# A change to a kernel

A Trainium2 kernel in raw Bass. Each change is traced through the code before it is run; then its result is given, and at the end why.

## The inputs

From the reference program:

~~~python
kernel_name = 'mk_conv_preact_d1_conv_nchw64_3bdc3f'
_drawn_inputs = setup_inputs
def setup_inputs(seed: int = 0):
    np.random.seed(seed)
    _w = jnp.asarray
    def _rec_inputs():
        import jax
        import jax.numpy as jnp
        _gk = jax.random.key(seed)
        x = -7.791e-05 + 0.5477 * jax.random.normal(jax.random.fold_in(_gk, 1), (16, 64, 256, 256), jnp.float32)
        return x
    x = _rec_inputs()
    def _L0_conv_setup():
        import jax, jax.numpy as jnp
        import numpy as np
        EPS = 0.001
        key = jax.random.key(seed)
        k1, k2 = jax.random.split(key)
        B, C, W, H = (16, 64, 256, 256)
        x = jax.random.normal(k1, (B, C, W, H), dtype=jnp.float32)
        keep = (jax.random.uniform(k2, (B, W, H)) < 0.3).astype(jnp.float32)
        x = x * keep[:, None, :, :]
        return {'x': x}
    _L0_conv_all = _L0_conv_setup()
    _L0_conv_in = {k: v for k, v in _L0_conv_all.items() if k in ()}
    del _L0_conv_all
    return {
        "x": x,
    }
def setup_inputs(seed=0):
    import zlib
    import numpy as np
    out = dict(_drawn_inputs(seed))
    spreads = {}
    factors = {}
    for name, (base, spread) in spreads.items():
        noise = np.random.default_rng([zlib.crc32(name.encode()), seed]).standard_normal(out[name].shape)
        drawn = base * np.exp(spread * noise) if base else spread * noise
        out[name] = jnp.asarray(drawn.astype(out[name].dtype))
    for name, factor in factors.items():
        out[name] = (out[name] * factor).astype(out[name].dtype)
    return out
~~~

## The kernel

This version passes the check below.

~~~python
from contextlib import ExitStack
import concourse.bass as bass
from concourse import mybir
ALU = mybir.AluOpType
ACT = mybir.ActivationFunctionType
F32 = mybir.dt.float32
BF16 = mybir.dt.bfloat16
I32 = mybir.dt.int32
AX_X = mybir.AxisListType.X
P = 128
GROUPS = 32
GN_EPS = 1e-5
BN_EPS = 1e-3
RING = 8
SPARE = 2
SUB_BLOCKS = 2
G_BUFS = 4
def norm_conv_kernel(nc: bass.Bass, x: bass.AP, out: bass.AP):
    B, C, W, H = x.shape
    HALVES = P // C
    N = W * H // HALVES
    BLOCKS = P // HALVES
    BLK = N // BLOCKS
    CHUNK = N // RING
    SUB = SUB_BLOCKS * BLK
    CHUNK_BLOCKS = CHUNK // BLK
    CHUNK_SUBS = CHUNK // SUB
    IMAGE_SUBS = N // SUB
    HALF_SUBS = IMAGE_SUBS // 2
    GROUP_P = P // GROUPS
    TILES = B * IMAGE_SUBS
    CONSTS = 9
    STORES = [B] * (RING - SPARE) + [B - 1] * SPARE + [1] * SPARE
    STATS = 6
    assert P % C == 0 and IMAGE_SUBS % G_BUFS == 0 and BLK <= 512 and CHUNK_SUBS * RING == IMAGE_SUBS and B >= 4
    x_rows = x.rearrange("b c w h -> b (c w h)").rearrange("b (p n) -> b p n", p=P)
    out_rows = out.rearrange("b c w h -> b (c w h)").rearrange("b (p n) -> b p n", p=P)
    ctx = ExitStack()
    with ctx:
        def sb(name, shape, dt=F32):
            return ctx.enter_context(nc.sbuf_tensor(name, shape, dt))
        def psum(name, shape):
            return ctx.enter_context(nc.psum_tensor(name, shape, F32))
        def sem(name):
            return ctx.enter_context(nc.semaphore(name))
        slots = sb("slots", [P, RING + SPARE, CHUNK])
        g = sb("g", [P, G_BUFS, SUB])
        nonzero = sb("nonzero", [P, B, BLK], BF16)
        stats = sb("stats", [P, RING, CHUNK_BLOCKS * STATS])
        mean_var = sb("mean_var", [P, 2])
        ch_stats = sb("ch_stats", [P, 2, B])
        ch_mean = ch_stats[:, 0, :]
        ch_var = ch_stats[:, 1, :]
        group_mean = sb("group_mean", [P, B])
        group_rstd = sb("group_rstd", [P, B])
        dev = sb("dev", [P, B])
        work_a = sb("work_a", [P, B])
        work_b = sb("work_b", [P, B])
        group_var = sb("group_var", [P, B])
        group_std = sb("group_std", [P, B])
        col = sb("col", [P, 8])
        bn_mean, bn_sum, n_max, bn_var, bn_std, bn_w, bn_inv, inv_total = (col[:, i:i + 1] for i in range(8))
        n_part = sb("n_part", [P, B])
        carrier = sb("carrier", [P, 1])[:, :]
        n_row = sb("n_row", [P, 1])[:, :]
        left_out = sb("left_out", [1, 1], I32)
        parity = sb("parity", [P, HALVES, C])
        band = sb("band", [P, 2 * P])
        group_avg = sb("group_avg", [P, P])
        chan_avg = sb("chan_avg", [P, P])
        ones = sb("ones", [P, P])
        first_x = sb("first_x", [P, B])
        first_g = sb("first_g", [P, B])
        first_m = sb("first_m", [P, B])
        first_out = sb("first_out", [P, B])
        pad = sb("pad", [P, B])
        has_pad = sb("has_pad", [P, B])
        tile_sums = sb("tile_sums", [P, 2])
        tile_acc = sb("tile_acc", [P, 1])[:, :]
        tile_x = slots[:, 0, 0:SUB]
        tile_y = slots[:, 1, 0:SUB]
        tile_c = slots[:, 2, 0:SUB]
        SPREAD_SLOT = 4
        spread = slots[:, SPREAD_SLOT, :].bitcast(BF16)[:, 0:BLOCKS * P] if CHUNK * 2 >= BLOCKS * P else \
            sb("spread", [P, BLOCKS * P], BF16)[:, :]
        pos_sum = [psum(f"pos_sum{i}", [P, BLK]) for i in range(2)]
        small_ps = psum("small_ps", [P, B])
        mask_ps = psum("mask_ps", [P, SUB_BLOCKS, 512])
        consts_ready = sem("consts_ready")
        band_ready = sem("band_ready")
        aggregated = sem("aggregated")
        kept = sem("kept")
        loaded = [sem(f"loaded{s}") for s in range(RING + SPARE)]
        stored = [sem(f"stored{s}") for s in range(RING + SPARE)]
        chunk_summed = sem("chunk_summed")
        dve_step = sem("dve_step")
        small_in = sem("small_in")
        small_out = sem("small_out")
        sqrt_in = sem("sqrt_in")
        sqrt_out = sem("sqrt_out")
        g_ready = sem("g_ready")
        g_summed = sem("g_summed")
        out_ready = sem("out_ready")
        mask_done = sem("mask_done")
        flag_ready = sem("flag_ready")
        spread_ready = sem("spread_ready")
        first_loaded = sem("first_loaded")
        first_mask = sem("first_mask")
        first_done = sem("first_done")
        first_stored = sem("first_stored")
        tile_loaded = sem("tile_loaded")
        tile_mask = sem("tile_mask")
        tile_step = sem("tile_step")
        tile_used = sem("tile_used")
        tile_out = sem("tile_out")
        tile_stored = sem("tile_stored")
        def column_slot(o_is_first, o_is_second, c):
            if o_is_first:
                return c
            if o_is_second:
                return RING + c if c < SPARE else c - SPARE
            return (c - SPARE) % RING
        def columns(c):
            return slice(c * CHUNK, (c + 1) * CHUNK)
        def load(sp, b, c, s):
            sp.dma_start(slots[:, s, :], x_rows[b, :, columns(c)]).then_inc(loaded[s], 16)
        block = ctx.enter_context(nc.Block())
        @block.sync
        def _(sp):
            for c in range(RING):
                load(sp, 0, c, c)
            with sp.Fori(1, B) as b:
                for c in range(RING):
                    sp.wait_ge(chunk_summed, b * RING + (c + 1 - RING))
                    load(sp, b, c, c)
            for c in range(RING):
                s = column_slot(False, True, c)
                if c >= SPARE:
                    sp.wait_ge(stored[s], 16)
                load(sp, 0, c, s)
            with sp.Fori(1, B - 1) as b:
                for c in range(RING):
                    s = column_slot(False, False, c)
                    sp.wait_ge(stored[s], b * 16 + (16 if c >= SPARE else 0))
                    load(sp, b, c, s)
            for s in range(RING + SPARE):
                sp.wait_ge(stored[s], STORES[s] * 16)
            sp.wait_ge(flag_ready, 1)
            any_left_out = sp.value_load(left_out[0:1, 0:1], min_val=0, max_val=B * W * H)
            with sp.If(any_left_out > 0):
                with nc.allow_non_contiguous_dma("the first position of every channel"):
                    sp.dma_start(first_x[:, :], x_rows.rearrange("b p n -> p b n")[:, :, 0]).then_inc(first_loaded, 16)
                for sweep in range(2):
                    with sp.Fori(0, B) as b:
                        with sp.Fori(0, IMAGE_SUBS) as t:
                            sp.wait_ge(tile_used, b * IMAGE_SUBS + t + (sweep * TILES + 1))
                            sp.dma_start(tile_x, x_rows[b, :, bass.ds(t * SUB, SUB)]).then_inc(tile_loaded, 16)
                sp.sem_inc(tile_stored, 16)
                with sp.Fori(0, B) as b:
                    with sp.Fori(0, IMAGE_SUBS) as t:
                        sp.wait_ge(tile_used, b * IMAGE_SUBS + t + (2 * TILES + 1))
                        sp.dma_start(tile_x, x_rows[b, :, bass.ds(t * SUB, SUB)]).then_inc(tile_loaded, 16)
                        sp.wait_ge(tile_out, b * IMAGE_SUBS + t + 1)
                        sp.dma_start(out_rows[b, :, bass.ds(t * SUB, SUB)], tile_y).then_inc(tile_stored, 16)
                sp.wait_ge(tile_stored, (TILES + 1) * 16)
                sp.wait_ge(first_done, 1)
                with nc.allow_non_contiguous_dma("the first position of every channel"):
                    sp.dma_start(out_rows.rearrange("b p n -> p b n")[0:P:HALVES, :, 0],
                                 first_out[0:P:HALVES, :]).then_inc(first_stored, 16)
                sp.wait_ge(first_stored, 16)
            sp.nop()
        @block.gpsimd
        def _(pool):
            pool.memset(ones[:, :], 1.0).then_inc(consts_ready, 1)
            pool.memset(parity[:, :, :], 1.0).then_inc(consts_ready, 1)
            pool.memset(group_avg[:, :], 1.0 / GROUP_P).then_inc(consts_ready, 1)
            pool.memset(chan_avg[:, :], 1.0 / (HALVES * B)).then_inc(consts_ready, 1)
            pool.wait_ge(consts_ready, 4)
            pool.affine_select(out=parity[:, :, :], in_=parity[:, :, :], compare_op=ALU.is_equal, fill=0.0, base=0,
                               pattern=[[-1, HALVES], [-HALVES, C]], channel_multiplier=1).then_inc(consts_ready, 1)
            def keep_blocks(t, width, step):
                v = t.rearrange("p (i j) -> p i j", j=width)
                pool.affine_select(out=v, in_=v, compare_op=ALU.is_ge, fill=0.0, base=0,
                                   pattern=[[-width, v.shape[1]], [0, width]],
                                   channel_multiplier=step).then_inc(consts_ready, 1)
            def keep_blocks_end(t, width, step):
                v = t.rearrange("p (i j) -> p i j", j=width)
                pool.affine_select(out=v, in_=v, compare_op=ALU.is_ge, fill=0.0, base=width - step,
                                   pattern=[[width, v.shape[1]], [0, width]],
                                   channel_multiplier=-step).then_inc(consts_ready, 1)
            keep_blocks(group_avg[:, :], GROUP_P, 1)
            keep_blocks(chan_avg[:, :], HALVES, 1)
            pool.wait_ge(consts_ready, 7)
            keep_blocks_end(group_avg[:, :], GROUP_P, 1)
            keep_blocks_end(chan_avg[:, :], HALVES, 1)
            pool.wait_ge(flag_ready, 1)
            any_left_out = pool.value_load(left_out[0:1, 0:1], min_val=0, max_val=B * W * H)
            with pool.If(any_left_out > 0):
                pool.wait_ge(stored[SPREAD_SLOT], STORES[SPREAD_SLOT] * 16)
                v = spread.rearrange("q (k c h) -> q k c h", c=C, h=HALVES)
                pool.memset(spread, 1.0).then_inc(spread_ready, 1)
                pool.wait_ge(spread_ready, 1)
                pool.affine_select(out=v, in_=v, compare_op=ALU.is_equal, fill=0.0, base=0,
                                   pattern=[[-HALVES, BLOCKS], [0, C], [-1, HALVES]],
                                   channel_multiplier=1).then_inc(spread_ready, 1)
            pool.nop()
        @block.scalar
        def _(act):
            for n in range(2):
                act.wait_ge(sqrt_in, n + 1)
                nc.scalar.activation(*((group_std[:, :], group_var[:, :]), (bn_std, bn_var))[n],
                                     ACT.Sqrt).then_inc(sqrt_out, 1)
            def store(b, o, c, s):
                act.wait_ge(out_ready, o * IMAGE_SUBS + (c + 1) * CHUNK_SUBS)
                act.dma_start(out_rows[b, :, columns(c)], slots[:, s, :]).then_inc(stored[s], 16)
            for c in range(RING):
                store(B - 1, 0, c, column_slot(True, False, c))
            for c in range(RING):
                store(0, 1, c, column_slot(False, True, c))
            with act.Fori(1, B - 1) as b:
                for c in range(RING):
                    store(b, b + 1, c, column_slot(False, False, c))
            act.wait_ge(flag_ready, 1)
            any_left_out = act.value_load(left_out[0:1, 0:1], min_val=0, max_val=B * W * H)
            with act.If(any_left_out > 0):
                act.wait_ge(sqrt_in, 3)
                nc.scalar.activation(bn_std, bn_var, ACT.Sqrt).then_inc(sqrt_out, 1)
            act.nop()
        @block.tensor
        def _(pe):
            def small(n, lhsT, rhs, width):
                pe.wait_ge(small_in, n)
                nc.tensor.matmul(small_ps[:, 0:width], lhsT, rhs, start=True, stop=True).then_inc(small_out, 1)
            pe.wait_ge(consts_ready, CONSTS)
            small(1, group_avg[:, :], ch_mean, B)
            small(2, group_avg[:, :], work_b[:, :], B)
            small(3, chan_avg[:, :], bn_sum, 1)
            small(4, chan_avg[:, :], bn_sum, 1)
            def sum_image(o, first):
                for s in range(IMAGE_SUBS):
                    half = s // HALF_SUBS
                    if s % HALF_SUBS == 0 and not first:
                        pe.wait_ge(mask_done, o * 2 + (half - 1))
                    pe.wait_ge(g_ready, o * IMAGE_SUBS + (s + 1))
                    for j in range(SUB_BLOCKS):
                        k = s * SUB_BLOCKS + j
                        last = nc.tensor.matmul(pos_sum[half][:, :], band[:, P - HALVES * k:2 * P - HALVES * k],
                                                g[:, s % G_BUFS, j * BLK:(j + 1) * BLK],
                                                start=(s % HALF_SUBS == 0 and j == 0),
                                                stop=(s % HALF_SUBS == HALF_SUBS - 1 and j == SUB_BLOCKS - 1))
                    last.then_inc(g_summed, 1)
            pe.wait_ge(band_ready, 2)
            sum_image(0, True)
            with pe.Fori(1, B) as o:
                sum_image(o, False)
            small(5, ones[:, :], n_row, 1)
            pe.wait_ge(flag_ready, 1)
            any_left_out = pe.value_load(left_out[0:1, 0:1], min_val=0, max_val=B * W * H)
            with pe.If(any_left_out > 0):
                pe.wait_ge(spread_ready, 2)
                nc.tensor.matmul(mask_ps[:, 0, 0:B], spread[:, 0:P], nonzero[:, :, 0],
                                 start=True, stop=True).then_inc(first_mask, 1)
                small(6, ones[:, :], n_part[:, :], B)
                for sweep in range(3):
                    with pe.Fori(0, B) as b:
                        with pe.Fori(0, IMAGE_SUBS) as t:
                            pe.wait_ge(tile_used, b * IMAGE_SUBS + t + (sweep * TILES + 1))
                            for j in range(SUB_BLOCKS):
                                last = nc.tensor.matmul(mask_ps[:, j, 0:BLK],
                                                        spread[:, bass.ds(t * (SUB_BLOCKS * P) + j * P, P)],
                                                        nonzero[:, b, :], start=True, stop=True)
                            last.then_inc(tile_mask, 1)
                    if sweep < 2:
                        small(7 + sweep, chan_avg[:, :], bn_sum, 1)
            pe.nop()
        def general_vector(dve, link, small, rsqrt):
            even = band[:, P:P + 1]
            dve.wait_ge(first_mask, 1)
            link(nc.vector.tensor_copy(first_m[:, :], mask_ps[:, 0, 0:B]))
            small(6)
            link(nc.vector.tensor_reduce(n_max, small_ps[:, :], AX_X, ALU.max))
            link(nc.vector.tensor_scalar(pad[:, :], small_ps[:, :], -1.0, n_max, ALU.mult, ALU.add))
            link(nc.vector.tensor_scalar(has_pad[:, :], pad[:, :], 0.0, None, ALU.is_gt))
            link(nc.vector.tensor_scalar(pad[:, :], pad[:, :], even, None, ALU.mult))
            link(nc.vector.tensor_scalar(inv_total, n_max, float(B), 1.0, ALU.mult, ALU.max))
            link(nc.vector.reciprocal(inv_total, inv_total))
            dve.wait_ge(first_loaded, 16)
            link(nc.vector.tensor_tensor(first_g[:, :], first_x[:, :], group_mean[:, :], ALU.subtract))
            link(nc.vector.tensor_tensor(first_g[:, :], first_g[:, :], group_rstd[:, :], ALU.mult))
            ops = [0]
            def sweep(n, tile_steps, done):
                with dve.Fori(0, B) as b:
                    with dve.Fori(0, IMAGE_SUBS) as t:
                        i = dve.snap(b * IMAGE_SUBS + t)
                        dve.wait_ge(tile_loaded, i * 16 + (n * TILES + 1) * 16)
                        dve.wait_ge(tile_mask, i + (n * TILES + 1))
                        if n == 2:
                            dve.wait_ge(tile_stored, (i + 1) * 16)
                        todo = tile_steps(b)
                        for k, step in enumerate(todo):
                            step().then_inc(tile_step, 1)
                            dve.wait_ge(tile_step, i * len(todo) + (ops[0] + k + 1))
                        for s in done:
                            dve.sem_inc(s, 1)
                ops[0] += TILES * len(todo)
            x_t = tile_x.rearrange("p (k j) -> p k j", k=SUB_BLOCKS)
            a_t, b_t, c_t, y_t = (v.rearrange("p (k j) -> p k j", k=SUB_BLOCKS)
                                  for v in (g[:, 0, :], g[:, 1, :], tile_c, tile_y))
            m_t = mask_ps[:, :, 0:BLK]
            V = nc.vector
            def g_of(b):
                return lambda: V.tensor_scalar(a_t, x_t, group_mean[:, bass.ds(b, 1)], group_rstd[:, bass.ds(b, 1)],
                                               ALU.subtract, ALU.mult)
            link(V.memset(tile_sums[:, :], 0.0))
            dve.sem_inc(tile_used, 1)
            sweep(0, lambda b: [
                g_of(b),
                lambda: V.scalar_tensor_tensor(out=b_t, in0=a_t, scalar=1.0, in1=m_t, op0=ALU.mult, op1=ALU.mult,
                                               accum_out=tile_acc),
                lambda: V.tensor_tensor(tile_sums[:, 0:1], tile_sums[:, 0:1], tile_acc, ALU.add),
            ], [tile_used])
            link(V.tensor_tensor(work_a[:, :], pad[:, :], first_g[:, :], ALU.mult))
            link(V.tensor_reduce(bn_w, work_a[:, :], AX_X, ALU.add))
            link(V.tensor_tensor(bn_sum, bn_w, tile_sums[:, 0:1], ALU.add))
            small(7)
            link(V.tensor_scalar(bn_mean, small_ps[:, 0:1], float(HALVES * B), inv_total, ALU.mult, ALU.mult))
            sweep(1, lambda b: [
                g_of(b),
                lambda: V.tensor_scalar(b_t, a_t, bn_mean, None, ALU.subtract),
                lambda: V.tensor_tensor(a_t, b_t, m_t, ALU.mult),
                lambda: V.scalar_tensor_tensor(out=b_t, in0=a_t, scalar=1.0, in1=a_t, op0=ALU.mult, op1=ALU.mult,
                                               accum_out=tile_acc),
                lambda: V.tensor_tensor(tile_sums[:, 1:2], tile_sums[:, 1:2], tile_acc, ALU.add),
            ], [tile_used])
            link(V.tensor_scalar(work_a[:, :], first_g[:, :], bn_mean, None, ALU.subtract))
            link(V.tensor_tensor(work_a[:, :], work_a[:, :], work_a[:, :], ALU.mult))
            link(V.tensor_tensor(work_a[:, :], work_a[:, :], pad[:, :], ALU.mult))
            link(V.tensor_reduce(bn_w, work_a[:, :], AX_X, ALU.add))
            link(V.tensor_tensor(bn_sum, bn_w, tile_sums[:, 1:2], ALU.add))
            small(8)
            link(V.tensor_scalar(bn_var, small_ps[:, 0:1], float(HALVES * B), inv_total, ALU.mult, ALU.mult))
            link(V.tensor_scalar(bn_var, bn_var, BN_EPS, None, ALU.add))
            rsqrt(3, bn_inv, bn_var, bn_std, bn_w)
            link(V.tensor_tensor(first_m[:, :], first_m[:, :], has_pad[:, :], ALU.max))
            link(V.tensor_scalar(work_a[:, :], first_m[:, :], -1.0, 1.0, ALU.mult, ALU.add))
            link(V.scalar_tensor_tensor(out=work_a[:, :], in0=first_m[:, :], scalar=bn_inv, in1=work_a[:, :],
                                        op0=ALU.mult, op1=ALU.add))
            link(V.tensor_tensor(first_g[:, :], first_g[:, :], work_a[:, :], ALU.mult))
            V.tensor_tensor(first_out[:, :], first_g[:, :], first_x[:, :], ALU.add).then_inc(first_done, 1)
            sweep(2, lambda b: [
                g_of(b),
                lambda: V.tensor_scalar(b_t, m_t, -1.0, 1.0, ALU.mult, ALU.add),
                lambda: V.scalar_tensor_tensor(out=c_t, in0=m_t, scalar=bn_inv, in1=b_t, op0=ALU.mult, op1=ALU.add),
                lambda: V.tensor_tensor(b_t, a_t, c_t, ALU.mult),
                lambda: V.tensor_tensor(y_t, b_t, x_t, ALU.add),
            ], [tile_used, tile_out])
        @block.vector
        def _(dve):
            steps = [0]
            def link(ins):
                steps[0] += 1
                ins.then_inc(dve_step, 1)
                dve.wait_ge(dve_step, steps[0])
            nc.vector.memset(band[:, :], 0.0).then_inc(band_ready, 1)
            dve.wait_ge(band_ready, 1)
            dve.wait_ge(consts_ready, CONSTS)
            nc.vector.tensor_reduce(band[:, P:P + HALVES], parity[:, :, :], AX_X, ALU.add).then_inc(band_ready, 1)
            with dve.Fori(0, B) as b:
                for c in range(RING):
                    dve.wait_ge(loaded[c], (b + 1) * 16)
                    for k in range(CHUNK_BLOCKS):
                        last = nc.vector.bn_stats(stats[:, c, k * STATS:(k + 1) * STATS],
                                                  slots[:, c, k * BLK:(k + 1) * BLK])
                    last.then_inc(chunk_summed, 1)
                dve.wait_ge(chunk_summed, (b + 1) * RING)
                nc.vector.memset(carrier, 0.0)
                nc.vector.bn_aggr(mean_var[:, :], stats.rearrange("p c s -> p (c s)")).then_inc(aggregated, 1)
                dve.wait_ge(aggregated, b + 1)
                nc.vector.tensor_copy(ch_stats[:, :, b], mean_var[:, :]).then_inc(kept, 1)
            dve.wait_ge(kept, B)
            def small(n):
                dve.sem_inc(small_in, 1)
                dve.wait_ge(small_out, n)
            def rsqrt(n, out_, var, std, t):
                dve.sem_inc(sqrt_in, 1)
                dve.wait_ge(sqrt_out, n)
                link(nc.vector.reciprocal(out_, std))
                link(nc.vector.tensor_tensor(t, out_, out_, ALU.mult))
                link(nc.vector.tensor_tensor(t, t, var, ALU.mult))
                link(nc.vector.tensor_scalar(t, t, -0.5, 1.5, ALU.mult, ALU.add))
                link(nc.vector.tensor_tensor(out_, out_, t, ALU.mult))
            small(1)
            link(nc.vector.tensor_copy(group_mean[:, :], small_ps[:, :]))
            link(nc.vector.tensor_tensor(dev[:, :], ch_mean, group_mean[:, :], ALU.subtract))
            link(nc.vector.tensor_tensor(work_a[:, :], dev[:, :], dev[:, :], ALU.mult))
            link(nc.vector.tensor_tensor(work_b[:, :], work_a[:, :], ch_var, ALU.add))
            small(2)
            link(nc.vector.tensor_scalar(group_var[:, :], small_ps[:, :], GN_EPS, None, ALU.add))
            rsqrt(1, group_rstd[:, :], group_var[:, :], group_std[:, :], work_a[:, :])
            link(nc.vector.tensor_tensor(dev[:, :], dev[:, :], group_rstd[:, :], ALU.mult))
            link(nc.vector.tensor_reduce(bn_sum, dev[:, :], AX_X, ALU.add))
            small(3)
            link(nc.vector.tensor_copy(bn_mean, small_ps[:, 0:1]))
            link(nc.vector.tensor_scalar(dev[:, :], dev[:, :], bn_mean, None, ALU.subtract))
            link(nc.vector.tensor_tensor(dev[:, :], dev[:, :], dev[:, :], ALU.mult))
            link(nc.vector.tensor_tensor(work_a[:, :], group_rstd[:, :], group_rstd[:, :], ALU.mult))
            link(nc.vector.tensor_tensor(work_a[:, :], work_a[:, :], ch_var, ALU.mult))
            link(nc.vector.tensor_tensor(work_a[:, :], work_a[:, :], dev[:, :], ALU.add))
            link(nc.vector.tensor_reduce(bn_sum, work_a[:, :], AX_X, ALU.add))
            small(4)
            link(nc.vector.tensor_scalar(bn_var, small_ps[:, 0:1], BN_EPS, None, ALU.add))
            rsqrt(2, bn_inv, bn_var, bn_std, bn_w)
            def normalise(b, o, s, slot, loads, first):
                if s % CHUNK_SUBS == 0:
                    dve.wait_ge(loaded[slot], loads * 16)
                if not first or s >= G_BUFS:
                    dve.wait_ge(g_summed, o * IMAGE_SUBS + (s + 1 - G_BUFS))
                    dve.wait_ge(out_ready, o * IMAGE_SUBS + (s + 1 - G_BUFS))
                nc.vector.tensor_scalar(g[:, s % G_BUFS, :], sub_tile(slot, s), group_mean[:, bass.ds(b, 1)],
                                        group_rstd[:, bass.ds(b, 1)], ALU.subtract, ALU.mult).then_inc(g_ready, 1)
            def add_residual(o, s, slot):
                dve.wait_ge(g_ready, o * IMAGE_SUBS + (s + 1))
                nc.vector.scalar_tensor_tensor(out=sub_tile(slot, s), in0=g[:, s % G_BUFS, :], scalar=bn_inv,
                                               in1=sub_tile(slot, s), op0=ALU.mult, op1=ALU.add).then_inc(out_ready, 1)
            def take_mask(b, o, half):
                dve.wait_ge(g_summed, o * IMAGE_SUBS + (half + 1) * HALF_SUBS)
                rows = slice(half * (P // 2), (half + 1) * (P // 2))
                nc.vector.tensor_scalar(nonzero[rows, b, :], pos_sum[half][rows, :], 0.0, 0.0, ALU.not_equal, ALU.add,
                                        accum_out=n_part[rows, bass.ds(b, 1)]).then_inc(mask_done, 1)
            def sub_tile(slot, s):
                h = s % CHUNK_SUBS
                return slots[:, slot, h * SUB:(h + 1) * SUB]
            def image(b, o, b_before, where, loads, slot_before):
                for s in range(IMAGE_SUBS):
                    c = s // CHUNK_SUBS
                    normalise(b, o, s, where(c), loads(c), b_before is None)
                    if s:
                        add_residual(o, s - 1, where((s - 1) // CHUNK_SUBS))
                    elif b_before is not None:
                        add_residual(o - 1, IMAGE_SUBS - 1, slot_before)
                    if s == 2 and b_before is not None:
                        take_mask(b_before, o - 1, 1)
                    if s == HALF_SUBS + 2:
                        take_mask(b, o, 0)
            image(B - 1, 0, None, lambda c: column_slot(True, False, c), lambda c: B, None)
            image(0, 1, B - 1, lambda c: column_slot(False, True, c),
                  lambda c: 1 if c < SPARE else B + 1, column_slot(True, False, RING - 1))
            assert column_slot(False, True, RING - 1) == column_slot(False, False, RING - 1)
            with dve.Fori(1, B - 1) as b:
                image(b, b + 1, b - 1, lambda c: column_slot(False, False, c),
                      lambda c: b + (B + 1 if c >= SPARE else B), column_slot(False, False, RING - 1))
            add_residual(B - 1, IMAGE_SUBS - 1, column_slot(False, False, RING - 1))
            take_mask(B - 2, B - 1, 1)
            dve.wait_ge(mask_done, 2 * B)
            link(nc.vector.tensor_reduce(n_row, n_part[:, :], AX_X, ALU.add))
            small(5)
            nc.vector.tensor_scalar(left_out[0:1, 0:1], small_ps[0:1, 0:1], -1.0, float(B * W * H),
                                    ALU.mult, ALU.add).then_inc(flag_ready, 1)
            dve.wait_ge(flag_ready, 1)
            any_left_out = dve.value_load(left_out[0:1, 0:1], min_val=0, max_val=B * W * H)
            with dve.If(any_left_out > 0):
                general_vector(dve, link, small, rsqrt)
            dve.nop()
def kernel(x):
    import numpy as _np
    import concourse.bacc as _bacc
    from concourse.bass_utils import run_bass_kernel_spmd as _run
    nc = _bacc.Bacc("TRN2", target_bir_lowering=False, num_devices=1)
    a = _np.ascontiguousarray(x)
    x_dram = nc.dram_tensor("in_x_dram", a.shape, mybir.dt.from_np(a.dtype), kind="ExternalInput").ap()
    out_dram = nc.dram_tensor("out_0_dram", a.shape, F32, kind="ExternalOutput").ap()
    norm_conv_kernel(nc, x_dram, out_dram)
    r = _run(nc, [{"in_x_dram": a}], core_ids=[0])
    return r.results[0]["out_0_dram"]
~~~

## The check

Each version is built for the chip and then run in the instruction-level simulator with its race detector on. The run must end, and the outputs must be finite and agree with the reference within bounds. A version can fail by a data race, a semaphore race, a deadlock, NaN or inf, wrong values, a read of memory that it has not written, or a refusal by the build. The simulator fills memory that was never written with NaN and refuses most reads of bytes that still belong to an earlier tile.

## Change 1, to the kernel above

~~~diff
--- before.py
+++ after.py
@@ -5,16 +5,19 @@
 ACT = mybir.ActivationFunctionType
 F32 = mybir.dt.float32
 BF16 = mybir.dt.bfloat16
+U8 = mybir.dt.uint8
 I32 = mybir.dt.int32
 AX_X = mybir.AxisListType.X
 P = 128
 GROUPS = 32
 GN_EPS = 1e-5
 BN_EPS = 1e-3
-RING = 8
-SPARE = 2
+RING = 16
+SPARE = 6
 SUB_BLOCKS = 2
 G_BUFS = 4
+MASK_LAG = 3
+LEAD = 2
 def norm_conv_kernel(nc: bass.Bass, x: bass.AP, out: bass.AP):
     B, C, W, H = x.shape
     HALVES = P // C
@@ -29,10 +32,10 @@
     HALF_SUBS = IMAGE_SUBS // 2
     GROUP_P = P // GROUPS
     TILES = B * IMAGE_SUBS
-    CONSTS = 9
+    CONSTS = 11
     STORES = [B] * (RING - SPARE) + [B - 1] * SPARE + [1] * SPARE
     STATS = 6
-    assert P % C == 0 and IMAGE_SUBS % G_BUFS == 0 and BLK <= 512 and CHUNK_SUBS * RING == IMAGE_SUBS and B >= 4
+    assert 2 * C == P and IMAGE_SUBS % G_BUFS == 0 and BLK <= 512 and CHUNK_SUBS * RING == IMAGE_SUBS and B >= 4 and LEAD <= CHUNK_SUBS
     x_rows = x.rearrange("b c w h -> b (c w h)").rearrange("b (p n) -> b p n", p=P)
     out_rows = out.rearrange("b c w h -> b (c w h)").rearrange("b (p n) -> b p n", p=P)
     ctx = ExitStack()
@@ -45,7 +48,7 @@
             return ctx.enter_context(nc.semaphore(name))
         slots = sb("slots", [P, RING + SPARE, CHUNK])
         g = sb("g", [P, G_BUFS, SUB])
-        nonzero = sb("nonzero", [P, B, BLK], BF16)
+        nonzero = sb("nonzero", [P, B, BLK], U8)
         stats = sb("stats", [P, RING, CHUNK_BLOCKS * STATS])
         mean_var = sb("mean_var", [P, 2])
         ch_stats = sb("ch_stats", [P, 2, B])
@@ -69,6 +72,7 @@
         group_avg = sb("group_avg", [P, P])
         chan_avg = sb("chan_avg", [P, P])
         ones = sb("ones", [P, P])
+        eps = sb("eps", [P, 2])
         first_x = sb("first_x", [P, B])
         first_g = sb("first_g", [P, B])
         first_m = sb("first_m", [P, B])
@@ -80,9 +84,11 @@
         tile_x = slots[:, 0, 0:SUB]
         tile_y = slots[:, 1, 0:SUB]
         tile_c = slots[:, 2, 0:SUB]
-        SPREAD_SLOT = 4
-        spread = slots[:, SPREAD_SLOT, :].bitcast(BF16)[:, 0:BLOCKS * P] if CHUNK * 2 >= BLOCKS * P else \
-            sb("spread", [P, BLOCKS * P], BF16)[:, :]
+        image_mask = slots[:, 3, :].bitcast(BF16)[:, 0:BLK]
+        first_mask = sb("first_mask", [P, B], BF16)
+        SPREAD_SLOTS = range(4, 4 + -(-BLOCKS * P * 2 // (CHUNK * 4)))
+        spread = slots[:, SPREAD_SLOTS[0]:SPREAD_SLOTS[-1] + 1, :].rearrange("p s n -> p (s n)") \
+            .bitcast(BF16)[:, 0:BLOCKS * P]
         pos_sum = [psum(f"pos_sum{i}", [P, BLK]) for i in range(2)]
         small_ps = psum("small_ps", [P, B])
         mask_ps = psum("mask_ps", [P, SUB_BLOCKS, 512])
@@ -105,7 +111,8 @@
         flag_ready = sem("flag_ready")
         spread_ready = sem("spread_ready")
         first_loaded = sem("first_loaded")
-        first_mask = sem("first_mask")
+        first_spread = sem("first_spread")
+        mask_given = sem("mask_given")
         first_done = sem("first_done")
         first_stored = sem("first_stored")
         tile_loaded = sem("tile_loaded")
@@ -175,28 +182,25 @@
             pool.memset(parity[:, :, :], 1.0).then_inc(consts_ready, 1)
             pool.memset(group_avg[:, :], 1.0 / GROUP_P).then_inc(consts_ready, 1)
             pool.memset(chan_avg[:, :], 1.0 / (HALVES * B)).then_inc(consts_ready, 1)
-            pool.wait_ge(consts_ready, 4)
+            pool.memset(eps[:, 0:1], GN_EPS).then_inc(consts_ready, 1)
+            pool.memset(eps[:, 1:2], BN_EPS).then_inc(consts_ready, 1)
+            pool.wait_ge(consts_ready, 6)
             pool.affine_select(out=parity[:, :, :], in_=parity[:, :, :], compare_op=ALU.is_equal, fill=0.0, base=0,
                                pattern=[[-1, HALVES], [-HALVES, C]], channel_multiplier=1).then_inc(consts_ready, 1)
-            def keep_blocks(t, width, step):
-                v = t.rearrange("p (i j) -> p i j", j=width)
-                pool.affine_select(out=v, in_=v, compare_op=ALU.is_ge, fill=0.0, base=0,
-                                   pattern=[[-width, v.shape[1]], [0, width]],
-                                   channel_multiplier=step).then_inc(consts_ready, 1)
-            def keep_blocks_end(t, width, step):
-                v = t.rearrange("p (i j) -> p i j", j=width)
-                pool.affine_select(out=v, in_=v, compare_op=ALU.is_ge, fill=0.0, base=width - step,
-                                   pattern=[[width, v.shape[1]], [0, width]],
-                                   channel_multiplier=-step).then_inc(consts_ready, 1)
-            keep_blocks(group_avg[:, :], GROUP_P, 1)
-            keep_blocks(chan_avg[:, :], HALVES, 1)
-            pool.wait_ge(consts_ready, 7)
-            keep_blocks_end(group_avg[:, :], GROUP_P, 1)
-            keep_blocks_end(chan_avg[:, :], HALVES, 1)
+            for base, step in ((0, 1), (None, -1)):
+                for t, width in ((group_avg, GROUP_P), (chan_avg, HALVES)):
+                    v = t[:, :].rearrange("p (i j) -> p i j", j=width)
+                    pool.affine_select(out=v, in_=v, compare_op=ALU.is_ge, fill=0.0,
+                                       base=width - 1 if base is None else base,
+                                       pattern=[[-width * step, P // width], [0, width]],
+                                       channel_multiplier=step).then_inc(consts_ready, 1)
+                if step == 1:
+                    pool.wait_ge(consts_ready, 9)
             pool.wait_ge(flag_ready, 1)
             any_left_out = pool.value_load(left_out[0:1, 0:1], min_val=0, max_val=B * W * H)
             with pool.If(any_left_out > 0):
-                pool.wait_ge(stored[SPREAD_SLOT], STORES[SPREAD_SLOT] * 16)
+                for s in SPREAD_SLOTS:
+                    pool.wait_ge(stored[s], STORES[s] * 16)
                 v = spread.rearrange("q (k c h) -> q k c h", c=C, h=HALVES)
                 pool.memset(spread, 1.0).then_inc(spread_ready, 1)
                 pool.wait_ge(spread_ready, 1)
@@ -206,10 +210,11 @@
             pool.nop()
         @block.scalar
         def _(act):
-            for n in range(2):
-                act.wait_ge(sqrt_in, n + 1)
-                nc.scalar.activation(*((group_std[:, :], group_var[:, :]), (bn_std, bn_var))[n],
-                                     ACT.Sqrt).then_inc(sqrt_out, 1)
+            act.wait_ge(consts_ready, CONSTS)
+            act.wait_ge(small_out, 2)
+            nc.scalar.activation(group_std[:, :], small_ps[:, :], ACT.Sqrt, bias=eps[:, 0:1]).then_inc(sqrt_out, 1)
+            act.wait_ge(small_out, 4)
+            nc.scalar.activation(bn_std, small_ps[:, 0:1], ACT.Sqrt, bias=eps[:, 1:2]).then_inc(sqrt_out, 1)
             def store(b, o, c, s):
                 act.wait_ge(out_ready, o * IMAGE_SUBS + (c + 1) * CHUNK_SUBS)
                 act.dma_start(out_rows[b, :, columns(c)], slots[:, s, :]).then_inc(stored[s], 16)
@@ -223,7 +228,7 @@
             act.wait_ge(flag_ready, 1)
             any_left_out = act.value_load(left_out[0:1, 0:1], min_val=0, max_val=B * W * H)
             with act.If(any_left_out > 0):
-                act.wait_ge(sqrt_in, 3)
+                act.wait_ge(sqrt_in, 1)
                 nc.scalar.activation(bn_std, bn_var, ACT.Sqrt).then_inc(sqrt_out, 1)
             act.nop()
         @block.tensor
@@ -258,26 +263,29 @@
             any_left_out = pe.value_load(left_out[0:1, 0:1], min_val=0, max_val=B * W * H)
             with pe.If(any_left_out > 0):
                 pe.wait_ge(spread_ready, 2)
-                nc.tensor.matmul(mask_ps[:, 0, 0:B], spread[:, 0:P], nonzero[:, :, 0],
-                                 start=True, stop=True).then_inc(first_mask, 1)
+                pe.wait_ge(mask_given, 1)
+                nc.tensor.matmul(mask_ps[:, 0, 0:B], spread[:, 0:P], first_mask[:, :],
+                                 start=True, stop=True).then_inc(first_spread, 1)
                 small(6, ones[:, :], n_part[:, :], B)
                 for sweep in range(3):
                     with pe.Fori(0, B) as b:
                         with pe.Fori(0, IMAGE_SUBS) as t:
+                            pe.wait_ge(mask_given, b + (sweep * B + 2))
                             pe.wait_ge(tile_used, b * IMAGE_SUBS + t + (sweep * TILES + 1))
                             for j in range(SUB_BLOCKS):
                                 last = nc.tensor.matmul(mask_ps[:, j, 0:BLK],
                                                         spread[:, bass.ds(t * (SUB_BLOCKS * P) + j * P, P)],
-                                                        nonzero[:, b, :], start=True, stop=True)
+                                                        image_mask, start=True, stop=True)
                             last.then_inc(tile_mask, 1)
                     if sweep < 2:
                         small(7 + sweep, chan_avg[:, :], bn_sum, 1)
             pe.nop()
-        def general_vector(dve, link, small, rsqrt):
+        def general_vector(dve, link, give, rsqrt_column):
             even = band[:, P:P + 1]
-            dve.wait_ge(first_mask, 1)
+            nc.vector.tensor_copy(first_mask[:, :], nonzero[:, :, 0]).then_inc(mask_given, 1)
+            dve.wait_ge(first_spread, 1)
             link(nc.vector.tensor_copy(first_m[:, :], mask_ps[:, 0, 0:B]))
-            small(6)
+            give(6)
             link(nc.vector.tensor_reduce(n_max, small_ps[:, :], AX_X, ALU.max))
             link(nc.vector.tensor_scalar(pad[:, :], small_ps[:, :], -1.0, n_max, ALU.mult, ALU.add))
             link(nc.vector.tensor_scalar(has_pad[:, :], pad[:, :], 0.0, None, ALU.is_gt))
@@ -290,6 +298,7 @@
             ops = [0]
             def sweep(n, tile_steps, done):
                 with dve.Fori(0, B) as b:
+                    nc.vector.tensor_copy(image_mask, nonzero[:, b, :]).then_inc(mask_given, 1)
                     with dve.Fori(0, IMAGE_SUBS) as t:
                         i = dve.snap(b * IMAGE_SUBS + t)
                         dve.wait_ge(tile_loaded, i * 16 + (n * TILES + 1) * 16)
@@ -321,8 +330,7 @@
             ], [tile_used])
             link(V.tensor_tensor(work_a[:, :], pad[:, :], first_g[:, :], ALU.mult))
             link(V.tensor_reduce(bn_w, work_a[:, :], AX_X, ALU.add))
-            link(V.tensor_tensor(bn_sum, bn_w, tile_sums[:, 0:1], ALU.add))
-            small(7)
+            give(7, V.tensor_tensor(bn_sum, bn_w, tile_sums[:, 0:1], ALU.add))
             link(V.tensor_scalar(bn_mean, small_ps[:, 0:1], float(HALVES * B), inv_total, ALU.mult, ALU.mult))
             sweep(1, lambda b: [
                 g_of(b),
@@ -336,11 +344,13 @@
             link(V.tensor_tensor(work_a[:, :], work_a[:, :], work_a[:, :], ALU.mult))
             link(V.tensor_tensor(work_a[:, :], work_a[:, :], pad[:, :], ALU.mult))
             link(V.tensor_reduce(bn_w, work_a[:, :], AX_X, ALU.add))
-            link(V.tensor_tensor(bn_sum, bn_w, tile_sums[:, 1:2], ALU.add))
-            small(8)
+            give(8, V.tensor_tensor(bn_sum, bn_w, tile_sums[:, 1:2], ALU.add))
             link(V.tensor_scalar(bn_var, small_ps[:, 0:1], float(HALVES * B), inv_total, ALU.mult, ALU.mult))
             link(V.tensor_scalar(bn_var, bn_var, BN_EPS, None, ALU.add))
-            rsqrt(3, bn_inv, bn_var, bn_std, bn_w)
+            dve.sem_inc(sqrt_in, 1)
+            dve.wait_ge(sqrt_out, 3)
+            link(V.tensor_scalar(bn_var, bn_var, -0.5, None, ALU.mult))
+            rsqrt_column(bn_inv, bn_var, bn_std, bn_w)
             link(V.tensor_tensor(first_m[:, :], first_m[:, :], has_pad[:, :], ALU.max))
             link(V.tensor_scalar(work_a[:, :], first_m[:, :], -1.0, 1.0, ALU.mult, ALU.add))
             link(V.scalar_tensor_tensor(out=work_a[:, :], in0=first_m[:, :], scalar=bn_inv, in1=work_a[:, :],
@@ -357,10 +367,24 @@
         @block.vector
         def _(dve):
             steps = [0]
-            def link(ins):
+            def note(ins):
                 steps[0] += 1
                 ins.then_inc(dve_step, 1)
+            def link(ins):
+                note(ins)
                 dve.wait_ge(dve_step, steps[0])
+            def give(n, ins=None, meanwhile=()):
+                if ins is None:
+                    dve.sem_inc(small_in, 1)
+                else:
+                    ins.then_inc(small_in, 1)
+                for step in meanwhile:
+                    step()
+                dve.wait_ge(small_out, n)
+            def rsqrt_column(out_, half_var, std, t):
+                link(nc.vector.reciprocal(out_, std))
+                link(nc.vector.tensor_scalar(t, half_var, out_, out_, ALU.mult, ALU.mult))
+                link(nc.vector.tensor_scalar(out_, t, 1.5, out_, ALU.add, ALU.mult))
             nc.vector.memset(band[:, :], 0.0).then_inc(band_ready, 1)
             dve.wait_ge(band_ready, 1)
             dve.wait_ge(consts_ready, CONSTS)
@@ -378,38 +402,9 @@
                 dve.wait_ge(aggregated, b + 1)
                 nc.vector.tensor_copy(ch_stats[:, :, b], mean_var[:, :]).then_inc(kept, 1)
             dve.wait_ge(kept, B)
-            def small(n):
-                dve.sem_inc(small_in, 1)
-                dve.wait_ge(small_out, n)
-            def rsqrt(n, out_, var, std, t):
-                dve.sem_inc(sqrt_in, 1)
-                dve.wait_ge(sqrt_out, n)
-                link(nc.vector.reciprocal(out_, std))
-                link(nc.vector.tensor_tensor(t, out_, out_, ALU.mult))
-                link(nc.vector.tensor_tensor(t, t, var, ALU.mult))
-                link(nc.vector.tensor_scalar(t, t, -0.5, 1.5, ALU.mult, ALU.add))
-                link(nc.vector.tensor_tensor(out_, out_, t, ALU.mult))
-            small(1)
-            link(nc.vector.tensor_copy(group_mean[:, :], small_ps[:, :]))
-            link(nc.vector.tensor_tensor(dev[:, :], ch_mean, group_mean[:, :], ALU.subtract))
-            link(nc.vector.tensor_tensor(work_a[:, :], dev[:, :], dev[:, :], ALU.mult))
-            link(nc.vector.tensor_tensor(work_b[:, :], work_a[:, :], ch_var, ALU.add))
-            small(2)
-            link(nc.vector.tensor_scalar(group_var[:, :], small_ps[:, :], GN_EPS, None, ALU.add))
-            rsqrt(1, group_rstd[:, :], group_var[:, :], group_std[:, :], work_a[:, :])
-            link(nc.vector.tensor_tensor(dev[:, :], dev[:, :], group_rstd[:, :], ALU.mult))
-            link(nc.vector.tensor_reduce(bn_sum, dev[:, :], AX_X, ALU.add))
-            small(3)
-            link(nc.vector.tensor_copy(bn_mean, small_ps[:, 0:1]))
-            link(nc.vector.tensor_scalar(dev[:, :], dev[:, :], bn_mean, None, ALU.subtract))
-            link(nc.vector.tensor_tensor(dev[:, :], dev[:, :], dev[:, :], ALU.mult))
-            link(nc.vector.tensor_tensor(work_a[:, :], group_rstd[:, :], group_rstd[:, :], ALU.mult))
-            link(nc.vector.tensor_tensor(work_a[:, :], work_a[:, :], ch_var, ALU.mult))
-            link(nc.vector.tensor_tensor(work_a[:, :], work_a[:, :], dev[:, :], ALU.add))
-            link(nc.vector.tensor_reduce(bn_sum, work_a[:, :], AX_X, ALU.add))
-            small(4)
-            link(nc.vector.tensor_scalar(bn_var, small_ps[:, 0:1], BN_EPS, None, ALU.add))
-            rsqrt(2, bn_inv, bn_var, bn_std, bn_w)
+            def product_with_sum(out_, a, b, total):
+                return nc.vector.scalar_tensor_tensor(out=out_, in0=a, scalar=1.0, in1=b, op0=ALU.mult,
+                                                      op1=ALU.mult, accum_out=total)
             def normalise(b, o, s, slot, loads, first):
                 if s % CHUNK_SUBS == 0:
                     dve.wait_ge(loaded[slot], loads * 16)
@@ -430,17 +425,43 @@
             def sub_tile(slot, s):
                 h = s % CHUNK_SUBS
                 return slots[:, slot, h * SUB:(h + 1) * SUB]
+            dve.sem_inc(small_in, 1)
+            dve.wait_ge(small_out, 1)
+            note(nc.vector.tensor_copy(group_mean[:, :], small_ps[:, :]))
+            link(nc.vector.tensor_tensor(dev[:, :], ch_mean, small_ps[:, :], ALU.subtract))
+            link(nc.vector.tensor_tensor(work_a[:, :], dev[:, :], dev[:, :], ALU.mult))
+            give(2, nc.vector.tensor_tensor(work_b[:, :], work_a[:, :], ch_var, ALU.add))
+            dve.wait_ge(sqrt_out, 1)
+            note(nc.vector.tensor_scalar(group_var[:, :], small_ps[:, :], GN_EPS, None, ALU.add))
+            link(nc.vector.reciprocal(group_rstd[:, :], group_std[:, :]))
+            link(nc.vector.scalar_tensor_tensor(out=work_a[:, :], in0=group_rstd[:, :], scalar=-0.5,
+                                                in1=group_rstd[:, :], op0=ALU.mult, op1=ALU.mult))
+            link(nc.vector.tensor_tensor(work_a[:, :], work_a[:, :], group_var[:, :], ALU.mult))
+            link(nc.vector.scalar_tensor_tensor(out=group_rstd[:, :], in0=work_a[:, :], scalar=1.5,
+                                                in1=group_rstd[:, :], op0=ALU.add, op1=ALU.mult))
+            give(3, product_with_sum(dev[:, :], dev[:, :], group_rstd[:, :], bn_sum), meanwhile=[
+                lambda: link(nc.vector.tensor_tensor(work_a[:, :], group_rstd[:, :], group_rstd[:, :], ALU.mult)),
+                lambda: note(product_with_sum(work_a[:, :], work_a[:, :], ch_var, bn_w)),
+                lambda: normalise(B - 1, 0, 0, 0, B, True),
+            ])
+            link(nc.vector.tensor_scalar(dev[:, :], dev[:, :], small_ps[:, 0:1], None, ALU.subtract))
+            link(product_with_sum(work_b[:, :], dev[:, :], dev[:, :], bn_sum))
+            give(4, nc.vector.tensor_tensor(bn_sum, bn_sum, bn_w, ALU.add), meanwhile=[
+                lambda: normalise(B - 1, 0, 1, 0, B, True),
+            ])
+            dve.wait_ge(sqrt_out, 2)
+            note(nc.vector.tensor_scalar(bn_var, small_ps[:, 0:1], BN_EPS, -0.5, ALU.add, ALU.mult))
+            rsqrt_column(bn_inv, bn_var, bn_std, bn_w)
             def image(b, o, b_before, where, loads, slot_before):
-                for s in range(IMAGE_SUBS):
-                    c = s // CHUNK_SUBS
-                    normalise(b, o, s, where(c), loads(c), b_before is None)
-                    if s:
-                        add_residual(o, s - 1, where((s - 1) // CHUNK_SUBS))
-                    elif b_before is not None:
-                        add_residual(o - 1, IMAGE_SUBS - 1, slot_before)
-                    if s == 2 and b_before is not None:
+                for s in range(LEAD if b_before is None else 0, IMAGE_SUBS):
+                    normalise(b, o, s, where(s // CHUNK_SUBS), loads(s // CHUNK_SUBS), b_before is None)
+                    if s >= LEAD:
+                        add_residual(o, s - LEAD, where((s - LEAD) // CHUNK_SUBS))
+                    else:
+                        add_residual(o - 1, IMAGE_SUBS - LEAD + s, slot_before)
+                    if s == MASK_LAG and b_before is not None:
                         take_mask(b_before, o - 1, 1)
-                    if s == HALF_SUBS + 2:
+                    if s == HALF_SUBS + MASK_LAG:
                         take_mask(b, o, 0)
             image(B - 1, 0, None, lambda c: column_slot(True, False, c), lambda c: B, None)
             image(0, 1, B - 1, lambda c: column_slot(False, True, c),
@@ -449,17 +470,17 @@
             with dve.Fori(1, B - 1) as b:
                 image(b, b + 1, b - 1, lambda c: column_slot(False, False, c),
                       lambda c: b + (B + 1 if c >= SPARE else B), column_slot(False, False, RING - 1))
-            add_residual(B - 1, IMAGE_SUBS - 1, column_slot(False, False, RING - 1))
+            for s in range(IMAGE_SUBS - LEAD, IMAGE_SUBS):
+                add_residual(B - 1, s, column_slot(False, False, RING - 1))
             take_mask(B - 2, B - 1, 1)
             dve.wait_ge(mask_done, 2 * B)
-            link(nc.vector.tensor_reduce(n_row, n_part[:, :], AX_X, ALU.add))
-            small(5)
+            give(5, nc.vector.tensor_reduce(n_row, n_part[:, :], AX_X, ALU.add))
             nc.vector.tensor_scalar(left_out[0:1, 0:1], small_ps[0:1, 0:1], -1.0, float(B * W * H),
                                     ALU.mult, ALU.add).then_inc(flag_ready, 1)
             dve.wait_ge(flag_ready, 1)
             any_left_out = dve.value_load(left_out[0:1, 0:1], min_val=0, max_val=B * W * H)
             with dve.If(any_left_out > 0):
-                general_vector(dve, link, small, rsqrt)
+                general_vector(dve, link, give, rsqrt_column)
             dve.nop()
 def kernel(x):
     import numpy as _np
~~~

### Trace

**1. The hunks.**
- RING 16, SPARE 6, MASK_LAG 3, LEAD 2, CONSTS 11, and a changed assert.
- `nonzero` becomes U8. New are `eps`, the bf16 tensor `first_mask`, `image_mask` in slot 3, and `spread` over several slots.
- The semaphore `first_mask` becomes `first_spread`, and `mask_given` is new.
- Pool has two more memsets, its affine selects as a loop, and waits per spread slot.
- ACT takes both roots straight from `small_ps` on `small_out`. `sqrt_in` serves only the branch.
- PE reads bf16 copies of the mask.
- DVE gets `note`, `give`, `rsqrt_column`, fused statistics, two early `normalise` calls and a residual lag of 2. The tail follows suit.

**2. Shapes.** N = 32768, CHUNK = 2048, SUB = 1024, BLK = 512, CHUNK_SUBS = 2, IMAGE_SUBS = 32 and HALF_SUBS = 16. The assert holds: 2*64 = 128, 2*16 = 32, and LEAD 2 <= 2.

**3. Does it fit?** In bytes per partition:
- slots 22*8192 = 180224, g 16384 (196608), nonzero 8192 (204800), stats 16*24*4 = 1536 (206336).
- mean_var 8 and ch_stats 128 (206472); seven [P,16] tensors 448 (206920); col 32, n_part 64, and three 4-byte tensors (207028).
- parity 512, band 1024, three 512-byte matrices (210100); eps 8, six first/pad tensors 384, tile_sums and tile_acc 12, first_mask 32.

The total is 210536. The Trainium skill's SBUF page gives 224 KiB less a 16 KiB scratch, about 212992. That leaves 2456 bytes; padding the eight tiny tensors to 32 bytes costs under 300. It fits. Semaphores number 44 + 27 = 71 of the 256 on the core, of which some are reserved.

**4. Slot rotation.** Order 0 uses slots 0..15. Order 1 uses 16..21 for c<6, then 0..9. Later orders use 10..15 for c<6, then 0..9. Stores per slot are 1+1+14 = 16 for 0..9, 1+14 = 15 for 10..15, and 1 for 16..21, which equals STORES. Load waits: order 1, c=6, slot 0 waits 16. At b=1, slot 10 waits 16 (its order 0 store) and slot 0 waits 32. At b=14, slot 0 waits 240 = 15 stores. DVE's load counts: order 1 gives 1 or 17; b=1 gives 17 for slot 10 and 18 for slot 0. These match the loads issued. Pass 1's load at b=1, c=0 waits `chunk_summed` 16+1-16 = 1, correct.

**5. Pool constants.** Six memsets reach 6, parity 7, two selects 9, wait 9, two more 11. The second round has base width-1, pattern +width and multiplier -1, identical to the removed `keep_blocks_end`. `eps` is read by ACT only after `act.wait_ge(consts_ready, CONSTS)`.

**6. Do ACT and DVE touch `small_ps` together?** A concurrent read would collide in a bank. For root 1, ACT waits `small_out` 2. DVE waits `small_out` 2 and then `dve.wait_ge(sqrt_out, 1)` before `group_var` reads the bank. Root 2 has `sqrt_out` 2 in the same place. PE's third matmul needs `small_in` 3, raised by a DVE instruction issued after the `sqrt_out` wait; the fifth comes after all images. ACT reading PSUM with an SBUF bias is allowed.

**7. Fused statistics, same-engine hazards.** VectorE needs a wait or an explicit drain for read-after-write on its own queue.
- `note(copy group_mean)` followed by `link(dev ...)`: both only read `small_ps`, and the link waits for step 2, which covers both.
- The increment in `give(2, ...)` is on the writer of `work_b` itself, after a linked `work_a`.
- `group_var` is noted, and the following link covers it before the multiply. Newton: work_a = -0.5*r*r*var, rstd = (work_a+1.5)*r. Right.
- `give(3, ...)` writes dev and bn_sum. Meanwhile `work_a` = rstd squared is linked, then the product with `ch_var` goes into work_a and bn_w under `note`. `normalise` touches g and slot 0 only.
- After `small_out` 3, which follows completion of dev and bn_sum, dev is centred. That link's count also covers bn_w. `bn_sum` is rewritten only after PE read it. The add of bn_sum and bn_w follows both.

The scalar `small_ps[:, 0:1]` is one fp32 pointer scalar; the PSUM page says pointer scalars do not count toward the one-PSUM-input limit.

**8. Does `accum_out` hold a plain sum with op1=mult?** The printed sweeps use the same form as a sum into `tile_acc`, then add it to `tile_sums`. The Trainium skill does not say how the op reduces. Nothing printed contradicts a sum; this remains a small uncertainty, since the main path now depends on it.

**9. BN root.** bn_var = -0.5(var+eps); t = bn_var*r*r; result (t+1.5)*r. The reciprocal's link covers the noted bn_var. `bn_mean` is no longer written on the main path; its only remaining readers are in the branch, after the branch writes it.

**10. Image loop.** Order 0: s=0 and s=1 are normalised early with slot 0 and loads B, raising g_ready to 2. The loop starts at s=2 with residual 0 from slot 0. At s=4, the waits are g_summed 1 and out_ready 1; residuals 0 and 1 are already issued, and PE has passed its small matmuls. At s=31, residual 29. Next image: s=0 handles 30 and s=1 handles 31, both in chunk 15, slot 15. For order 2 the preceding slot is 9 under both mappings. At s=1 of order o the out_ready wait is 32o-2, reached by residual 29. The tail handles 30 and 31. No count is skipped.

**11. Deadlock through the longer lag?** Chunk 15's store needs residual 31, issued after normalise s=1 of the next image, which needs only chunk 0. That is slot 16 (free) or slot 10 (stored an image or more earlier). Masks: half 0 is taken at s=19, needing g_summed 32o+16; half 1 at s=3 of the next. PE at half 0 of o waits 2o-1, given at s=19 earlier; at half 1 it waits 2o, given at s=3. No cycle. The two pos_sum tensors occupy separate 2 KiB banks.

**12. U8 mask.** Values are 0 or 1 written to SBUF, with the accumulator in fp32 `n_part`. PE never receives U8: both uses are copied to bf16.

**13. Branch.** `spread` takes 16384 bytes, slots 4 and 5, both waited. `image_mask` in slot 3: could a store still read it? DVE passes `first_loaded` 16 first, and SP issues that DMA after all `stored` waits. `mask_given` values: 1, then sweep*B+b+2, matching PE. Overwriting for b+1 follows `tile_mask` of b's last tile. Third root: sqrt_in 1, sqrt_out 3, then bn_var is scaled by -0.5 after ACT's read. small_in 5 to 8 line up with PE's 5 to 8.

**14. Weighing.** No fault was found. The riskiest new access is ACT's direct read of `small_ps` beside DVE, closed by `dve.wait_ge(sqrt_out, 1)` and its twin. Residual doubt lies in the SBUF margin and the accumulator's reduction. The forecast is a pass.

Verdict before the run: it passes the check (chance of passing: 85 in 100).

### Result

The version passed the check.

## Why change 1 passed

A near version failed with a data race:

~~~text
PsumBankConflict: PSUM bank conflict (core 0): Activation READ(small_ps) and the earlier DVE READ(small_ps) both use PSUM bank 2, partitions 0-31, and nothing orders them: the earlier instruction is DVE instruction #1079 and engine Activation is only synchronized with DVE instructions through #1078.
[cut]
~~~

From that version to this one:

~~~diff
--- before.py
+++ after.py
@@ -270,6 +270,6 @@
                 for sweep in range(3):
                     with pe.Fori(0, B) as b:
-                        pe.wait_ge(mask_given, b + (sweep * B + 2))
                         with pe.Fori(0, IMAGE_SUBS) as t:
+                            pe.wait_ge(mask_given, b + (sweep * B + 2))
                             pe.wait_ge(tile_used, b * IMAGE_SUBS + t + (sweep * TILES + 1))
                             for j in range(SUB_BLOCKS):
@@ -432,6 +432,6 @@
             link(nc.vector.tensor_tensor(work_a[:, :], dev[:, :], dev[:, :], ALU.mult))
             give(2, nc.vector.tensor_tensor(work_b[:, :], work_a[:, :], ch_var, ALU.add))
+            dve.wait_ge(sqrt_out, 1)
             note(nc.vector.tensor_scalar(group_var[:, :], small_ps[:, :], GN_EPS, None, ALU.add))
-            dve.wait_ge(sqrt_out, 1)
             link(nc.vector.reciprocal(group_rstd[:, :], group_std[:, :]))
             link(nc.vector.scalar_tensor_tensor(out=work_a[:, :], in0=group_rstd[:, :], scalar=-0.5,
@@ -450,6 +450,6 @@
                 lambda: normalise(B - 1, 0, 1, 0, B, True),
             ])
+            dve.wait_ge(sqrt_out, 2)
             note(nc.vector.tensor_scalar(bn_var, small_ps[:, 0:1], BN_EPS, -0.5, ALU.add, ALU.mult))
-            dve.wait_ge(sqrt_out, 2)
             rsqrt_column(bn_inv, bn_var, bn_std, bn_w)
             def image(b, o, b_before, where, loads, slot_before):
~~~

The easiest place to break is `small_ps`, which ACT now reads itself. `act.wait_ge(small_out, 2)` releases the first root on the same matmul that releases DVE in `give(2, ...)`. DVE reads the same tensor to form `group_var`.

In this version `dve.wait_ge(sqrt_out, 1)` stands before that read, so DVE starts only after ACT's activation has completed. `dve.wait_ge(sqrt_out, 2)` does the same before `bn_var`.

The near version noted each DVE read first and waited afterwards. Its wait still protected `group_std` and `bn_std` before `reciprocal`, but not the bank. The message reports exactly an ACT read against an earlier DVE read in bank 2. The pair is likely the first root: `group_var` is the next DVE compute after the one that writes `work_b`, and ACT is synchronized just one instruction short of it. At the second root a `normalise` stands between. The third moved line, PE's `mask_given` wait, lies in the `any_left_out > 0` branch and orders no read of `small_ps`.

The rule comes from the message. The Trainium skill's PSUM page agrees: on trn2 two engines reading one bank and quadrant together raise `PSUM_COLLISION` and may return wrong data, so the near version could be harmful there if the two reads overlap.

The next matmul cannot meet ACT's read either: `small_in` 3 is raised by a DVE instruction issued after the `sqrt_out` wait.

The trace in hindsight. The forecast was right. Step 6 decided it: it asked whether ACT and DVE read `small_ps` together and closed the question with the `sqrt_out` waits that the near version had placed too late.

Step 3 is false in "the eight tiny tensors". Seven are under 32 bytes: `mean_var`, `carrier`, `n_row`, `left_out`, `eps`, `tile_sums` and `tile_acc`. Padding them to 32 bytes costs 184, so the space finding stands. Step 7 is false in "touches g and slot 0 only": `normalise` also reads `group_mean` and `group_rstd`. Both were written before earlier `link` waits that cover them, so its finding of no hazard stands.

The pass settles, for the build and the simulator, the SBUF margin and step 8's doubt about the sum in `accum_out` on the main path. Whether the branch behind `any_left_out > 0` was entered is not printed, so step 13 rests on tracing alone.

To carry over. When a change lets ACT read a PSUM result that DVE also reads, check that one engine's read waits for the other's completion; a shared wait on the matmul does not order the two reads, and a wait placed after the DVE read protects only later instructions.
